# A change to a kernel

A Trainium2 kernel in Tile. Each change is traced through the code before it is run; then its result is given, and at the end why.

## The inputs

From the reference program:

~~~python
kernel_name = 'mk_gnn_ffn_d4_gnn_r16_bab3b4'
~~~

The reference program's inputs, by name, type and shape:

~~~text
x: float32 [625, 512]
src: int32 [20000]
dst: int32 [20000]
edge_attr_4: float32 [20000, 4]
edge_attr_8: float32 [20000, 8]
L0_gnn_W1: float32 [512, 512]
L0_gnn_b1: float32 [512]
L0_gnn_W2: float32 [512, 512]
L0_gnn_b2: float32 [512]
L0_ffn_Ws: float32 [512, 8]
L0_ffn_bs: float32 [8]
L0_ffn_W1: float32 [8, 512, 128]
L0_ffn_b1: float32 [8, 128]
L0_ffn_W2: float32 [8, 128, 512]
L0_ffn_b2: float32 [8, 512]
L1_gnn_W_up0: float32 [128, 128]
L1_gnn_W_up1: float32 [128, 128]
L1_gnn_W_mlp1: float32 [8, 64]
L1_gnn_W_mlp2: float32 [64, 64]
L1_gnn_W_mlp3: float32 [64, 64]
L1_gnn_W_mlp4: float32 [64, 512]
L1_gnn_W_out0: float32 [256, 128]
L1_gnn_W_out1: float32 [256, 128]
L1_ffn_W1: float32 [128, 512]
L1_ffn_b1: float32 [128]
L1_ffn_W2: float32 [128, 128]
L1_ffn_b2: float32 [128]
L1_ffn_W3: float32 [512, 128]
L1_ffn_b3: float32 [512]
L2_gnn_W: float32 [512, 1024]
L2_gnn_b: float32 [512]
L2_ffn_W_ih: float32 [4, 2048, 512]
L2_ffn_W_hh: float32 [4, 2048, 512]
L2_ffn_b_ih: float32 [4, 2048]
L2_ffn_b_hh: float32 [4, 2048]
L2_ffn_W_sel: float32 [4, 1536]
L2_ffn_b_sel: float32 [4]
L3_gnn_W_l: float32 [512, 512]
L3_gnn_b_l: float32 [512]
L3_gnn_W_r: float32 [512, 512]
L3_gnn_gamma: float32 [512]
L3_gnn_beta: float32 [512]
L3_ffn_w_q: float32 [512, 512]
L3_ffn_keys: float32 [8, 256, 2, 32]
L3_ffn_weight_down_embed: float32 [4096, 512]
L3_ffn_weight_up_embed: float32 [4096, 512]
~~~

## The kernel

This version passes the check below. Parts that the changes do not touch are left out, as marked.

~~~python
import math
from contextlib import ExitStack
import concourse.bass as bass
import concourse.tile as tile
from concourse import mybir
from concourse.bass import ds
from concourse.masks import make_identity
from concourse._compat import with_exitstack
F32 = mybir.dt.float32
BF16 = mybir.dt.bfloat16
F16 = mybir.dt.float16
I32 = mybir.dt.int32
# ... lines 13 to 19 left out
DVE = mybir.EngineType.DVE
# ... lines 21 to 27 left out
EG = 4
# ... lines 29 to 34 left out
def kernel_body(ctx: ExitStack, tc: tile.TileContext, a: dict, out: bass.AP):
# ... lines 36 to 91 left out
    with tc.tile_pool(name="ab1", bufs=1) as ab1:
# ... lines 93 to 117 left out
        with tc.tile_pool(name="abw", bufs=2) as abw, \
                tc.tile_pool(name="abps0", bufs=1, space=PSUM) as psum:
# ... lines 120 to 154 left out
        with tc.tile_pool(name="ab", bufs=1) as ab, \
                tc.tile_pool(name="abps", bufs=1, space=PSUM) as abps:
# ... lines 157 to 169 left out
            with tc.tile_critical(), ExitStack() as sems:
                te, ac, ve = nc.tensor, nc.scalar, nc.vector
                p2d, d2p, p2e, e2p, p2a, a2p = (
                    sems.enter_context(nc.semaphore(f"ab_{n}"))
                    for n in ("p2d", "d2p", "p2e", "e2p", "p2a", "a2p"))
                def take(engine, sem, n):
                    engine.wait_ge(sem, n).then_inc(sem, -n)
# ... lines 177 to 188 left out
                ve.sem_inc(p2d, EG)
                for i in range(NT):
                    name, only, cur, end = loop(ve, "d", i)
                    nc.br(name, engines=only)
                    with nc.body(name, valid_engines=only):
                        j = ve.snap(cur, min_val=0, max_val=EJ - EG)
                        for v in range(EG):
                            ve.tensor_scalar(hd[v], nodes[:, tok(i)], dst_f[:, ds(j + v, 1)], None,
                                             ALU.is_equal).wait_op(p2d, v + 1, "sem-ge")
# ... lines 198 to 207 left out
                def layers(ends):
                    for k in ends:
                        out_ = (h1, h2, h3w[:, ds(ac.snap(o3, min_val=0, max_val=LAST), 2 * P)])[k]
                        ac.activation(out_, hid[k], AF.Silu, scale=s2 if k else s1).wait_op(
                            p2a, 3 - k, "sem-ge").then_inc(a2p, 1)
# ... lines 213 to 216 left out
                ac.sem_inc(a2p, 3)
                ac.sem_inc(e2p, 2)
# ... lines 219 to 234 left out
                def layer(k):
                    rhs = (ea8[:, ds(te.snap(at, min_val=0, max_val=LAST), 2 * P)], h1, h2)[k]
                    te.matmul(hid[k], (wm1, wm2, wm3)[k], rhs, start=True, stop=True).wait_op(
                        a2p, 2 if k == 2 else 3, "sem-ge").then_inc(p2a, 1)
# ... lines 239 to 241 left out
                for i in range(NT):
# ... lines 243 to 247 left out
                    with nc.body(name, valid_engines=only):
                        for v in range(EG):
                            for k, part in enumerate(parts):
                                mm = te.matmul(acc[i % 2][k][:, 0:part.stop - part.start], hd[v],
                                               hs[v][:, part], start=False, stop=False)
                                if k == 0:
                                    mm.wait_op(d2p, v + 1, "sem-ge")
                            mm.then_inc(p2d, 1)
# ... lines 256 to 269 left out
        with tc.tile_pool(name="abps2", bufs=2, space=PSUM) as psum:
# ... lines 271 to 278 left out
    with tc.tile_pool(name="w0", bufs=1) as w0:
# ... lines 280 to 299 left out
        with tc.tile_pool(name="l0", bufs=1) as l0, tc.tile_pool(name="l0w", bufs=2) as l0w, \
                tc.tile_pool(name="l0ps", bufs=2, space=PSUM) as psum:
# ... lines 302 to 378 left out
    with tc.tile_pool(name="l1", bufs=1) as l1:
# ... lines 380 to 394 left out
        with tc.tile_pool(name="l1u", bufs=1) as l1u, tc.tile_pool(name="l1uw", bufs=2) as l1uw, \
                tc.tile_pool(name="l1ups", bufs=2, space=PSUM) as psum:
# ... lines 397 to 413 left out
        with tc.tile_pool(name="ed", bufs=1) as ed, \
                tc.tile_pool(name="eacc", bufs=1, space=PSUM) as eacc:
# ... lines 416 to 429 left out
            with tc.tile_critical(), ExitStack() as sems:
                te, ac, ve, gp = nc.tensor, nc.scalar, nc.vector, nc.gpsimd
                TURN = (0, 2, 1, 3)
                h3w = h3T.rearrange("p g e -> p (g e)")
                def semaphore(name):
                    return sems.enter_context(nc.semaphore(f"l1_{name}"))
                def take(engine, sem, n):
                    engine.wait_ge(sem, n).then_inc(sem, -n)
                p2d_t, p2d_s, p2a, p2e, e2p, a2p, a2p_h, d2a, d2p, d2d, d2g, g2g, g2d_arm = (semaphore(n) for n in (
                    "p2d_t", "p2d_s", "p2a", "p2e", "e2p", "a2p", "a2p_h", "d2a", "d2p", "d2d", "d2g", "g2g", "g2d_arm"))
                g2d = [semaphore(f"g2d{v}") for v in range(EG)]
# ... lines 441 to 447 left out
                ve.sem_inc(d2g, EG)
                for v in range(EG):
                    gp.inc_swdge_sem([g2d[v]], [16], mode="add")
                for i in range(NT):
                    name, only, cur, end = loop(gp, "g", i)
                    nc.br(name, engines=only)
                    with nc.body(name, valid_engines=only):
                        j = gp.snap(cur, min_val=0, max_val=EJ - EG)
                        for v in range(EG):
                            gp.tensor_copy(who[:, v:v + 1], src_i[:, ds(j + TURN[v], 1)]).wait_op(
                                d2g, v + 1, "sem-ge").then_inc(g2g, 1)
                            take(gp, g2g, 1)
                            gp.inc_swdge_sem([g2d[v]], [16], mode="sub")
                            gp.sem_inc(g2d_arm, 1)
                            gp.indirect_dma_start(
                                out=se[v].rearrange("p m v -> p (m v)"), out_offset=None, in_=up,
                                in_offset=bass.IndirectOffsetOnAxis(ap=who[:, v:v + 1],
                                                                    axis=0)).then_inc(g2d[v], 16)
# ... lines 466 to 469 left out
                for i in range(NT):
                    name, only, cur, end = loop(ve, "d", i)
                    nc.br(name, engines=only)
                    with nc.body(name, valid_engines=only):
                        j = ve.snap(cur, min_val=0, max_val=EJ - EG)
                        for v in range(EG):
# ... lines 476 to 478 left out
                            ve.tensor_scalar(hot[b], nodes[:, tok(i)],
                                             dst_f[:, ds(j + TURN[v], 1)], None, ALU.is_equal).wait_op(p2d_s, v + 1, "sem-ge")
                            take(ve, g2d_arm, 1)
                            ve.wait_ge(g2d[v], 16)
                            ve.tensor_scalar(d1, se[v][:, 1, :], y[1], None, ALU.mult).then_inc(
                                d2d, 1)
                            ve.scalar_tensor_tensor(d2, se[v][:, 2, :], y[2], d1, ALU.mult,
                                                    ALU.add).wait_op(
                                d2d, 3 * v + 1, "sem-ge").then_inc(d2d, 1)
                            ve.tensor_tensor(
                                aw[b], tp[v][:, 0:256].rearrange("p (k v) -> p k v", k=2),
                                se[v][:, 0:1, :].to_broadcast([P, 2, 128]), ALU.mult).wait_op(
                                p2d_t, v + 1, "sem-ge").then_inc(d2a, 1)
                            ve.scalar_tensor_tensor(d3, se[v][:, 3, :], y[3], d2, ALU.mult,
                                                    ALU.add).wait_op(
                                d2d, 3 * v + 2, "sem-ge").then_inc(d2d, 1)
                            ve.scalar_tensor_tensor(
                                msg[b][1][:, 1:4, :],
                                tp[v][:, 256:384].unsqueeze(1).to_broadcast([P, 3, 128]), y[0],
                                se[v][:, 1:4, :], ALU.mult, ALU.mult).then_inc(d2g, 1)
                            ve.tensor_tensor(msg[b][1][:, 0, :], tp[v][:, 384:512], d3,
                                             ALU.mult).wait_op(
                                d2d, 3 * v + 3, "sem-ge").then_inc(d2p, 1)
# ... lines 502 to 507 left out
                cg, less_g = ac.alloc_register("l1_cols"), ac.alloc_register("l1_less")
# ... lines 509 to 514 left out
                ac.sem_inc(e2p, 2)
                for i in range(NT):
# ... lines 517 to 520 left out
                    with nc.body(name, valid_engines=only):
                        j = ac.snap(cur, min_val=0, max_val=EJ - EG)
                        for v in range(EG):
# ... lines 524 to 530 left out
                            for m in range(4):
                                last = ac.activation(msg[b][0][:, m, :], aw[b][:, min(m, 1), :],
                                                     AF.Copy, scale=ea4[:, m, ds(j + TURN[v], 1)])
                                if m == 0:
                                    last.wait_op(d2a, v + 1, "sem-ge")
                            last.then_inc(a2p, 1)
# ... lines 537 to 549 left out
                def radial(v):
# ... lines 551 to 553 left out
                    if v == 0:
                        mm.wait_op(a2p_h, 1, "sem-ge")
                    mm.then_inc(p2d_t, 1)
                def sums(i, v, n):
                    for k in range(2):
# ... lines 559 to 561 left out
                        mm.wait_op(d2p if k else a2p, n, "sem-ge").then_inc(p2d_s if k else p2a, 1)
                te.sem_inc(p2d_s, 2)
                te.sem_inc(p2a, 2)
# ... lines 565 to 603 left out
        with tc.tile_pool(name="l1ow", bufs=2) as l1ow, \
                tc.tile_pool(name="l1ops", bufs=2, space=PSUM) as psum:
# ... lines 606 to 624 left out
    with tc.tile_pool(name="w2", bufs=1) as w2:
# ... lines 626 to 628 left out
        with tc.tile_pool(name="rk", bufs=1) as rk, tc.tile_pool(name="rkw", bufs=3) as rkw:
# ... lines 630 to 651 left out
            with tc.tile_pool(name="rkps0", bufs=1, space=PSUM) as psum:
# ... lines 653 to 674 left out
            df, big = (rk.tile([128, steps], F32, name=n) for n in ("df", "big"))
            cnt = rk.tile([128, 1], F32, name="moved")
            flag = rk.tile([1, 1], I32, name="flag")
            with tc.tile_pool(name="rkps", bufs=1, space=PSUM) as psum:
# ... lines 679 to 681 left out
                with tc.tile_critical(), ExitStack() as sems:
                    te, ac, ve = nc.tensor, nc.scalar, nc.vector
                    three = [PE, mybir.EngineType.Activation, DVE]
                    class Channel:
                        def __init__(self, name, reader):
                            self.sem = sems.enter_context(nc.semaphore(name))
                            self.reader, self.n = reader, 0
                        def mark(self, ins):
                            ins.then_inc(self.sem, 1)
                            self.n += 1
                            return self, self.n
                    def after(ins, token):
                        return ins.wait_op(token[0].sem, token[1], "sem-ge") if token else ins
# ... lines 695 to 699 left out
                    a2p, p2a, p2d, d2a, a2d, d2p, d2d = channels
# ... lines 701 to 705 left out
                    with nc.body("rk_sweep", valid_engines=three):
                        ready = [None] * 3
                        for old, new in ((vs[0], vs[1]), (vs[1], vs[0])):
# ... lines 709 to 715 left out
                            for s in range(4):
# ... lines 717 to 746 left out
                                elif s == 3:
# ... lines 748 to 755 left out
                                    for ch in chunks:
# ... lines 757 to 760 left out
                                        ready[ch] = d2a.mark(wait(ve, t))
# ... lines 762 to 772 left out
                        d2p.mark(wait(ve, dd))
                        ready = d2a.mark(wait(ve, dd))
# ... lines 775 to 780 left out
            with tc.tile_pool(name="rkps2", bufs=2, space=PSUM) as psum:
# ... lines 782 to 797 left out
        with tc.tile_pool(name="l2", bufs=1) as l2, tc.tile_pool(name="l2w", bufs=2) as l2w, \
                tc.tile_pool(name="l2ps", bufs=2, space=PSUM) as psum:
# ... lines 800 to 820 left out
        with tc.tile_pool(name="gxk", bufs=1) as gxk:
            nT = gxk.tile([128, NC, N], F32, name="nT")
            with tc.tile_pool(name="gxn", bufs=1) as gxn, \
                    tc.tile_pool(name="gxps0", bufs=2, space=PSUM) as psum:
# ... lines 825 to 827 left out
            with tc.tile_pool(name="gxw", bufs=2) as gxw, \
                    tc.tile_pool(name="gxps", bufs=3, space=PSUM) as psum:
# ... lines 830 to 862 left out
        M, CH = 12, 4
        LC = (N - 1) // M
        Q0 = LC // CH // 2
        with tc.tile_pool(name="ls", bufs=1) as ls, \
                tc.tile_pool(name="lsps", bufs=1, space=PSUM) as psum:
            xr = ls.tile([128, 8 * LC], F32, name="xr")
# ... lines 869 to 871 left out
            wsel = ls.tile([128, 8, 8], F32, name="wsel")
            nc.sync.dma_start(wsel, a["L2_ffn_W_selhc"])
            ringv = ls.tile([128, 128 * M * CH + 4 * CH], F32, name="ring")
            ring = ringv[:, 0:128 * M * CH].rearrange("p (h c m r b) -> p h c m r b", h=2, c=16,
                                                      m=M, b=4)
            NS = LC // CH
            seen = ls.tile([128, NS * 8 * M], F32, name="seen")
            nc.vector.memset(seen, 1e6)
            now = ls.tile([128, 8 * M], F32, name="now")
            nc.vector.memset(now, 2e6)
            cc = ls.tile([128, 8 * M + 1], F32, name="cc")
            cs = cc[:, 1:8 * M + 1].rearrange("p (k m two) -> p k m two", k=4, two=2)[:, :, :, 0]
            ff = ls.tile([128, 8 * M], F32, name="ff")
            nc.vector.memset(ff, 0.0)
            h = ls.tile([128, 4, M], F32, name="h")
            hm = ls.tile([128, 4, 4, M], F32, name="hm")
            col = {n: ls.tile([128, w], F32, name=n) for n, w in
                   (("tig", 256), ("tf", 128), ("to", 128), ("txi", 256), ("txf", 256),
                    ("ui", 8 * M), ("uf", 8 * M), ("gig", 8 * M), ("gf", 4 * M), ("go", 4 * M),
# ... lines 891 to 898 stand in the diff
            ix_f = ls.tile([M, 1], F32, name="ix_f")
            mdv = ls.tile([M, 5 * M + 1], F32, name="md")
            md = mdv[:, 0:4 * M].rearrange("p (c m) -> p c m", m=M)
            nc.vector.memset(mdv, 0.0)
            nc.vector.tensor_copy(mdv[:, 4 * M:5 * M], ident[0:M, 0:M])
            nc.vector.tensor_copy(mdv[:, 5 * M:5 * M + 1], ident[0:M, 0:1])
            cells = ls.tile([1, 1], F32, name="cells")
            W1 = 5 * M + 1
            wj = ls.tile([1, W1], F32, name="wj")
            wtab = ls.tile([1, 4 * W1], F32, name="wtab")
            nc.vector.memset(wtab, 0.0)
# ... lines 910 to 915 left out
            wc = ls.tile([1, W1], F32, name="wc")
            nc.vector.tensor_copy(wc, wtab[:, 0:W1])
            hs = ls.tile([128, 4, M], F32, name="hs")
            tick = ls.tile([1, 1], F32, name="tick")
            nc.vector.memset(hs, 0.0)
            state = ls.tile([128, 2, 4, M], F32, name="state")
            df, dq, dr = (ls.tile([128, 8 * M], F32, name=n) for n in ("df", "dq", "dr"))
            ind = ls.tile([128, M + 1], F32, name="ind")
            nc.vector.memset(ind, 0.0)
            awake = ls.tile([128, M], F32, name="awake")
            nc.vector.memset(awake, 1.0)
            flag = ls.tile([1, 1], F32, name="flag")
            cell = ls.tile([M, 4, M], F32, name="cell")
# ... lines 929 to 931 left out
            mbv = psum.tile([128, 5 * M + 1], F32, name="mb")
            mb = mbv[:, 0:4 * M].rearrange("p (c m) -> p c m", m=M)
            up = mbv[:, 4 * M:5 * M].bitcast(I32).unsqueeze(1).to_broadcast([128, 4, M])
# ... lines 935 to 942 left out
            zero = ls.tile([1, 512], BF16, name="zero")
            nc.vector.memset(zero, 0.0)
            g0 = ls.tile([128, 4, 4], F32, name="g0")
            nc.sync.dma_start(g0, gx[:, 0:4, 0, :])
            c0, h0 = ls.tile([128, 4], F32, name="c0"), ls.tile([128, 4], F32, name="h0")
            s3 = [ls.tile([128, 4], F32, name=f"s3{i}") for i in range(3)]
            nc.scalar.activation(s3[0], g0[:, 0, :], AF.Sigmoid)
            nc.scalar.activation(s3[1], g0[:, 1, :], AF.Tanh)
            nc.vector.tensor_tensor(c0, s3[0], s3[1], ALU.mult)
            nc.scalar.activation(s3[1], c0, AF.Tanh)
            nc.scalar.activation(s3[2], g0[:, 3, :], AF.Sigmoid)
            nc.vector.tensor_tensor(h0, s3[1], s3[2], ALU.mult)
            nc.gpsimd.memset(hall, 0.0)
            nc.vector.tensor_copy(hall[:, 0, :], h0)
            nc.vector.tensor_copy(cs, c0.unsqueeze(2).to_broadcast([128, 4, M]))
            nc.vector.tensor_copy(h, h0.unsqueeze(2).to_broadcast([128, 4, M]))
            with tc.tile_critical(), ExitStack() as sems:
                def semaphore(name):
# ... lines 961 to 974 stand in the diff
                    else:
                        engine.br_ne(go_on, 0, on_true=first, on_false=end)
                te = nc.tensor
                at, left, any_r, hot_r, go_on, test = (te.alloc_register(f"ls_{n}") for n in (
                    "at", "left", "any", "hot", "go_on", "test"))
                none = 0x4B000000
                only = [PE]
                def gates(c, lhs, dst, o, w, ks, first, last):
                    mms = []
                    for k in ks:
                        for j in range(4):
# ... lines 986 to 991 left out
                te.reg_mov(at, 8 * CH * Q0)
                te.reg_mov(left, CH)
# ... lines 994 to 999 left out
                def logits(of_h):
                    if not of_h:
                        step = te.snap(at, min_val=0, max_val=8 * (LC - 1))
                        te.matmul(pl, ident[:, 0:M], xr[:, ds(step, 8)], start=True, stop=False)
                    for k in range(4):
# ... lines 1005 to 1007 left out
                        if k == 0:
                            mm.wait_op(d2p_h if of_h else a2p, 1, "sem-ge")
                    return mm
                def new_hot(engine, hot, most, test):
                    engine.reg_mov(hot, 0)
                    for c, bit in ((1, 7), (2, 11), (3, 15)):
                        engine.reg_alu(test, most, bit, ALU.logical_shift_right)
                        engine.reg_alu(test, test, 1, ALU.bitwise_and)
                        engine.reg_alu(test, test, c, ALU.mult)
                        engine.reg_add(hot, hot, test)
                def most_of(engine, most, cells_r):
                    engine.reg_alu(most, cells_r, (7 - M // 2) * 0x1111, ALU.add)
                    engine.reg_alu(most, most, 0x8888, ALU.bitwise_and)
                te.br_ne(left, 0, on_true="ls_step", on_false="ls_end")
# ... lines 1022 to 1024 left out
                with nc.body("ls_h", valid_engines=only):
                    logits(True).then_inc(p2d, 1)
# ... lines 1027 to 1031 left out
                for c in (1, 0, 2, 3):
                    with nc.body(f"ls_hot{c}", valid_engines=only):
                        gates(c, h, pig, 0, 256, (0, 1), True, False)
                        te.matmul(mbv, ones[0:M, :], mdv, start=True, stop=True).wait_op(
                            d2p_m, 1, "sem-ge").then_inc(p2d, 1)
                        gates(c, h, pig, 0, 256, (2, 3), True, True)[-1].then_inc(p2d, 1)
                        te.reg_load(any_r, cells.bitcast(I32)).wait_op(d2p_f, 1, "sem-ge")
# ... lines 1039 to 1063 left out
                with nc.body("ls_close", valid_engines=only):
                    others(False).then_inc(p2d_x, 1)
                    te.br_eq(hot_r, 1, on_true="ls_rest1", on_false="ls_back0")
                for c, nxt in ((0, "ls_back2"), (2, "ls_rest3")):
                    with nc.body(f"ls_back{c}", valid_engines=only):
                        te.br_eq(hot_r, c, on_true=f"ls_rest{c}", on_false=nxt)
                for c in (1, 0, 2, 3):
                    with nc.body(f"ls_rest{c}", valid_engines=only):
                        for dst, o in ((pf, 256), (po, 384)):
                            mms = gates(c, hm[:, c], dst, o, 128, range(4), True, True)
                            if o == 256:
                                mms[0].wait_op(d2p_o, 1, "sem-ge")
                            mms[-1].then_inc(p2d, 1)
                        te.br("ls_next")
                with nc.body("ls_next", valid_engines=only):
                    for sem in (d2p_h, d2p_m, d2p_f, d2p_o, a2p):
                        take(te, sem, 1)
                    te.reg_add(at, at, 8)
                    te.reg_add(left, left, -1)
                    te.br_eq(left, 1, on_true="ls_count", on_false="ls_near")
                with nc.body("ls_count", valid_engines=only):
                    te.wait_ge(g2p_e, 1)
                    te.matmul(pcnt, ones[:, 0:1], ind, start=True, stop=True).wait_op(
                        d2p_h, 1, "sem-ge")
                    for i in range(2):
                        te.matmul(pm[:, i:i + 1], ind[:, i:i + M], ones[:, 0:1], start=True,
                                  stop=True)
                    take(te, g2p_e, 1)
                    te.br("ls_near")
                with nc.body("ls_near", valid_engines=only):
                    te.br_eq(left, 0, on_true="ls_chunk", on_false="ls_step")
                with nc.body("ls_chunk", valid_engines=only):
                    te.reg_mov(left, CH)
                    most_of(te, test, any_r)
                    te.br_eq(test, 0, on_true="ls_wrap", on_false="ls_new")
# ... lines 1099 to 1101 left out
                with nc.body("ls_wrap", valid_engines=only):
                    te.br_lt(at, 8 * LC, on_true="ls_mid", on_false="ls_pass")
                with nc.body("ls_mid", valid_engines=only):
                    logits(False)
                    te.reg_load(go_on, flag.bitcast(I32)).wait_op(d2p_h, 1, "sem-ge")
                    te.br_eq(go_on, 0, on_true="ls_end0", on_false="ls_h")
                with nc.body("ls_pass", valid_engines=only):
                    te.reg_mov(at, 0)
                    te.reg_load(go_on, flag.bitcast(I32)).wait_op(d2p_e, 1, "sem-ge")
                    take(te, d2p_e, 1)
                    te.br_eq(go_on, 0, on_true="ls_end1", on_false="ls_step")
                with nc.body("ls_end0", valid_engines=only):
                    te.matmul(pl, h[:, 3, :], wsel[:, 3, :], start=False, stop=True)
                    te.br("ls_end")
                with nc.body("ls_end1", valid_engines=only):
# ... lines 1117 to 1125 stand in the diff
                    n = 0
                def mark(ins):
                    ins.then_inc(d2d, 1)
                    Count.n += 1
                    return Count.n
                def after(ins, n, sem=None):
                    return ins.wait_op(sem or d2d, n, "sem-ge")
                def gv(t, g=2):
                    return t.rearrange("p (g b m) -> p g b m", g=g, m=M)
                def tv(t, g=2):
                    return t.rearrange("p (g b r) -> p g b r", g=g, r=32)[:, :, :, 0:M]
                def hot_input(o, g):
# ... lines 1138 to 1146 stand in the diff
                ve.reg_mov(on_v, 1)
                ve.reg_mov(own_v, 1)
                ve.reg_mov(left_v, CH)
                take(ve, filled_v, 1)
                ve.br_ne(on_v, 0, on_true="ls_v", on_false="ls_vend")
                with nc.body("ls_v", valid_engines=only_v):
                    Count.n = 1
                    n = mark(after(ve.max(mx, pl), 1, p2d))
                    n = mark(after(ve.max_index(ix, mx, pl), n))
                    n = mark(after(ve.tensor_copy(ix_f, ix[:, 0:1]), n))
                    after(ve.scalar_tensor_tensor(
                        md, cell, ix_f, mdv[:, 4 * M:5 * M].unsqueeze(1).to_broadcast([M, 4, M]),
                        ALU.is_equal, ALU.mult), n).then_inc(d2p_m, 1)
                    after(ve.scalar_tensor_tensor(wj, mbv[0:1], 1.0, wc, ALU.mult, ALU.mult,
                                                  accum_out=cells), 2, p2d).then_inc(d2p_f, 1)
# ... lines 1162 to 1170 stand in the diff
                def last_gates(f_input, o_input):
                    n = mark(after(ve.transpose(col["tf"], pf[:, 0:128]), 4, p2d))
                    after(ve.tensor_tensor(gv(col["gf"], 1), tv(col["tf"], 1), f_input(), ALU.add),
                          n).then_inc(d2a, 1)
                    mark(after(ve.tensor_tensor(cc[:, 2:8 * M + 1:2], col["si"], col["tg"],
                                                ALU.mult), 3, a2d))
                    n = mark(after(ve.transpose(col["to"], po[:, 0:128]), 5, p2d))
                    ve.wait_ge(d2d, n)
                    after(ve.tensor_tensor_scan(cc[:, 0:8 * M], ff, cc[:, 1:8 * M + 1], 0.0,
                                                ALU.mult, ALU.add), 4, a2d).then_inc(d2a, 1)
                    ve.tensor_tensor(gv(col["go"], 1), tv(col["to"], 1), o_input(),
                                     ALU.add).then_inc(d2a, 1)
                with nc.body("ls_va", valid_engines=only_v):
                    n = mark(after(ve.transpose(col["tig"], pig[:, 0:256]), 3, p2d))
# ... lines 1185 to 1200 stand in the diff
                    n = mark(after(ve.transpose(col["txi"], px[:, 0:256]), 1, p2d_x))
# ... lines 1202 to 1215 stand in the diff
                    after(ve.tensor_tensor(h, *flat, ALU.mult), 1, a2d).then_inc(d2p_h, 1)
# ... lines 1217 to 1227 stand in the diff
                with nc.body("ls_vl", valid_engines=only_v):
                    take(ve, s2d_e, 1)
                    take(ve, g2d_e, 1)
                    take(ve, a2d_e, 1)
                    ve.tensor_reduce(flag, pcnt, AX.X, ALU.add)
                    ve.scalar_tensor_tensor(
                        mdv[:, 4 * M:5 * M],
                        pm[:, ds(ve.snap(own_v, min_val=0, max_val=1), 1)].to_broadcast([M, M]),
                        0.0, mdv[:, 4 * M:5 * M], ALU.is_gt, ALU.mult)
                    ve.tensor_copy(awake, mbv[:, 4 * M:5 * M])
                    ve.reg_mov(own_v, 1)
                    ve.br("ls_vh")
                with nc.body("ls_vh", valid_engines=only_v):
                    new_h().then_inc(d2a, 1)
                    ve.br_eq(left_v, 0, on_true="ls_chunk_v", on_false="ls_v")
                with nc.body("ls_chunk_v", valid_engines=only_v):
                    ve.wait_ge(d2d, 1).then_inc(d2a_e, 1)
                    for sem in (d2g_e, d2s_e):
                        ve.sem_inc(sem, 1)
                    ve.reg_load(on_v, flag.bitcast(I32))
                    ve.reg_mov(left_v, CH)
                    most_of(ve, any_v, any_v)
                    ve.br_eq(any_v, 0, on_true="ls_turn", on_false="ls_new_v")
                with nc.body("ls_new_v", valid_engines=only_v):
                    new_hot(ve, hot_v, any_v, ring_v)
                    ve.tensor_copy(wc, wtab[:, ds(ve.snap(hot_v, min_val=0, max_val=3) * W1, W1)])
# ... lines 1254 to 1262 stand in the diff
                    ve.wait_ge(a2d_e, 1)
                    Count.n = 1
                    for i, state_of in enumerate((h, cs)):
                        n = mark(ve.copy_predicated(state[:, i], up, state_of))
                    n = mark(ve.tensor_copy(mdv[:, 4 * M:5 * M], ident[0:M, 0:M]))
                    ve.wait_ge(d2d, n)
                    for i, (state_of, first) in enumerate(((h, h0), (cs, c0))):
                        mark(ve.tensor_copy(state_of[:, :, 1:M], state[:, i, :, 0:M - 1]))
                        n = mark(ve.tensor_copy(state_of[:, :, 0:1], first.unsqueeze(2)))
                    ve.wait_ge(d2d, n).then_inc(d2p_e, 1)
                    ve.sem_inc(d2d, 1 - n)
                    ve.reg_mov(t_v, 0)
                    ve.reg_mov(own_v, guess_v)
                    ve.reg_mov(guess_v, 0)
                    ve.br("ls_go_v")
                with nc.body("ls_go_v", valid_engines=only_v):
                    ve.br_ne(on_v, 0, on_true="ls_v", on_false="ls_vend")
                nc.switch_bb("ls_vend")
                ac = nc.scalar
                on_a, t_a, less_a = (ac.alloc_register(f"ls_a{n}") for n in range(3))
                def step_h():
                    return hallv[:, ds(ac.snap(t_a, min_val=0, max_val=LC - 1), 1)].rearrange(
                        "p r b m -> p (r b) m")
                ac.reg_mov(t_a, CH * Q0)
                only_a = [mybir.EngineType.Activation]
                ac.sem_inc(a2p, 1)
                ac.sem_inc(a2d_e, 1)
                ac.sem_inc(a2g_e, 1)
                nc.br("ls_a", engines=only_a)
                with nc.body("ls_a", valid_engines=only_a):
                    for u in range(CH):
                        ac.activation(col["si"], col["gig"][:, 0:4 * M], AF.Sigmoid).wait_op(
                            d2a, 5 * u + 1, "sem-ge")
                        ac.activation(col["tg"], col["gig"][:, 4 * M:8 * M], AF.Tanh).then_inc(
                            a2d, 1)
                        ac.activation(ff[:, 1:8 * M:2], col["gf"], AF.Sigmoid).wait_op(
                            d2a, 5 * u + 2, "sem-ge").then_inc(a2d, 1)
                        ac.activation(col["tc"], cc[:, 1:8 * M + 1:2], AF.Tanh).wait_op(
                            d2a, 5 * u + 3, "sem-ge").then_inc(a2p, 1)
                        ac.activation(col["so"], col["go"], AF.Sigmoid).wait_op(
                            d2a, 5 * u + 4, "sem-ge").then_inc(a2d, 1)
                        ac.activation(step_h(), hs, AF.Identity).wait_op(
                            d2a, 5 * u + 5, "sem-ge").then_inc(a2a, 1)
                        ac.reg_add(t_a, t_a, 1)
                        ac.reg_alu(less_a, t_a, LC, ALU.is_lt)
                        ac.reg_alu(t_a, t_a, less_a, ALU.mult)
                        ac.activation(hs, step_h(), AF.Identity).wait_op(
                            a2a, u + 1, "sem-ge").then_inc(a2d, 1)
                    take(ac, a2a, CH)
                    take(ac, d2a, 5 * CH)
                    take(ac, d2a_e, 1)
                    take(ac, g2a_e, 1)
                    nv = now.rearrange("p (s k m) -> p s k m", s=2, m=M)
                    ac.activation(nv[:, 0], h, AF.Identity)
                    ac.activation(nv[:, 1], cs, AF.Identity).then_inc(a2a_e, 1)
                    ac.wait_ge(a2a_e, 1).then_inc(a2g_e, 1)
                    ac.sem_inc(a2d_e, 1)
                    take(ac, a2a_e, 1)
                    ac.reg_load(on_a, flag.bitcast(I32))
                    ac.br_ne(on_a, 0, on_true="ls_a", on_false="ls_aend")
                nc.switch_bb("ls_aend")
# ... lines 1324 to 1398 stand in the diff
                only_s = [mybir.EngineType.SP]
                gxv = gx[:, :, 1:N, :].rearrange("p c (m r) b -> p c m (r b)", m=M)
                def fill(half, r):
                    for c in range(16):
# ... lines 1403 to 1409 stand in the diff
                sy.reg_mov(next_s, 4 * CH * (Q0 + 1))
                sy.reg_mov(on_s, 1)
                sy.br_ne(on_s, 0, on_true="ls_s1", on_false="ls_send")
                for half in (1, 0):
                    with nc.body(f"ls_s{half}", valid_engines=only_s):
                        fill(half, sy.snap(next_s, min_val=0, max_val=4 * (LC - CH)))
                        sy.reg_add(next_s, next_s, 4 * CH)
                        sy.br_lt(next_s, 4 * LC, on_true=f"ls_sw{half}", on_false=f"ls_sz{half}")
                    with nc.body(f"ls_sz{half}", valid_engines=only_s):
# ... lines 1419 to 1425 stand in the diff
                nc.switch_bb("ls_send")
    with tc.tile_pool(name="l3", bufs=1) as l3:
        wl = l3.tile([128, NC, D], F32, name="wl")
        nc.sync.dma_start(wl, a["L3_gnn_W_lT"].rearrange("(c p) d -> p c d", p=128))
        wr = l3.tile([128, NC, D], F32, name="wr")
        nc.sync.dma_start(wr, a["L3_gnn_W_rT"].rearrange("(c p) d -> p c d", p=128))
        bgb = l3.tile([128, 3, NC], F32, name="bgb")
        for i, name in enumerate(("b_l", "gamma", "beta")):
            nc.sync.dma_start(bgb[:, i, :], a[f"L3_gnn_{name}c"])
        wq = l3.tile([128, NC, D], F32, name="wq")
        nc.sync.dma_start(wq, a["L3_ffn_w_q"].rearrange("(c p) d -> p c d", p=128))
# ... lines 1437 to 1442 left out
        with tc.tile_pool(name="l3g", bufs=1) as l3g, tc.tile_pool(name="l3w", bufs=2) as l3w, \
                tc.tile_pool(name="l3ps", bufs=2, space=PSUM) as psum:
# ... lines 1445 to 1462 left out
            for c in range(NC):
                cols = slice(c * 128, (c + 1) * 128)
                for i, (o, w) in enumerate(HALVES):
# ... lines 1466 to 1489 left out
        with tc.tile_pool(name="pr", bufs=1) as pr, tc.tile_pool(name="prw", bufs=2) as prw, \
                tc.tile_pool(name="prps", bufs=2, space=PSUM) as psum:
# ... lines 1492 to 1605 left out
~~~

## The check

Each version is built for the chip and then run in the instruction-level simulator with its race detector on. The run must end, and the outputs must be finite and agree with the reference within bounds. A version can fail by a data race, a semaphore race, a deadlock, NaN or inf, wrong values, a read of memory that it has not written, or a refusal by the build. The simulator fills memory that was never written with NaN and refuses most reads of bytes that still belong to an earlier tile. Tile gives a tile its slot at its first write; tiles of one tag take their slots in the order in which the code first writes them, while other ready work may be reordered; a deadlock over slots is found when the kernel is built.

## Change 1, to the kernel above

~~~diff
--- before.py
+++ after.py
@@ -891,8 +891,8 @@
                     ("si", 4 * M), ("tg", 4 * M), ("tc", 4 * M), ("so", 4 * M))}
             mbx = ls.tile([128, 4, M], F32, name="mbx")
             hot_m = ls.tile([128, M], F32, name="hot_m")
-            gm = ls.tile([128, 4, 4, 4, M], F32, name="gm")
-            g2 = ls.tile([128, 2, 8 * M], F32, name="g2")
+            gm = ls.tile([128, 4, 16 * M], F32, name="gm")
+            g2 = ls.tile([128, 2, 16 * M], F32, name="g2")
             gs = ls.tile([128, 16 * M], F32, name="gs")
             mx = ls.tile([M, 8], F32, name="mx")
             ix = ls.tile([M, 8], U32, name="ix")
@@ -961,14 +961,13 @@
                     return sems.enter_context(nc.semaphore(f"ls_{name}"))
                 def take(engine, sem, n):
                     engine.wait_ge(sem, n).then_inc(sem, -n)
-                p2d, d2a, a2d, d2d, a2p, d2g, g2d, g2g, p2d_x, a2a = (semaphore(n) for n in (
-                    "p2d", "d2a", "a2d", "d2d", "a2p", "d2g", "g2d", "g2g", "p2d_x", "a2a"))
+                p2d, d2a, a2d, d2d, a2p, g2g, p2d_x, a2a = (semaphore(n) for n in (
+                    "p2d", "d2a", "a2d", "d2d", "a2p", "g2g", "p2d_x", "a2a"))
                 d2p_h, d2p_m, d2p_f, d2p_o = (semaphore(f"d2p_{n}") for n in "hmfo")
                 d2p_e, d2a_e, d2g_e, d2s_e, s2d_e, g2d_e, a2d_e, a2g_e, a2a_e, g2p_e, g2a_e = (
                     semaphore(f"{n}_e") for n in ("d2p", "d2a", "d2g", "d2s", "s2d", "g2d", "a2d",
                                                   "a2g", "a2a", "g2p", "g2a"))
-                freed, filled, filled_v, landed = (semaphore(n) for n in (
-                    "freed", "filled", "filled_v", "landed"))
+                filled_v, landed = (semaphore(n) for n in ("filled_v", "landed"))
                 def back(engine, go_on, half, first, second, end):
                     if half == 0:
                         engine.br_eq(go_on, 0, on_true=end, on_false=second)
@@ -1117,9 +1116,12 @@
                     te.br("ls_end")
                 nc.switch_bb("ls_end")
                 ve = nc.vector
-                hot_v, on_v, t_v, left_v, any_v, half_v, ring_v, own_v, guess_v = (
-                    ve.alloc_register(f"ls_v{n}") for n in range(9))
+                hot_v, on_v, t_v, left_v, any_v, half_v, ring_v, own_v, guess_v, at_v = (
+                    ve.alloc_register(f"ls_v{n}") for n in range(10))
                 only_v = [DVE]
+                of_cell = [mb[:, c].unsqueeze(1).unsqueeze(1).to_broadcast([128, 4, 4, M])
+                           for c in range(4)]
+                gm4 = gm.rearrange("p c (g b m) -> p c g b m", g=4, m=M)
                 hallv = hall[:, 1:N, :].rearrange("p (m r) b -> p r b m", m=M)
                 GW = M * CH * 4
                 class Count:
@@ -1138,9 +1140,13 @@
                     r = ve.snap(ring_v, min_val=0, max_val=GW * 28 + 4 * (CH - 1)) + o * GW
                     return ringv[:, ds(r, g * GW)].rearrange(
                         "p (g m r b) -> p g r b m", g=g, m=M, b=4)[:, :, 0]
+                def cell_input(c):
+                    r = ve.snap(at_v, min_val=0, max_val=GW * 16 + 4 * (CH - 1)) + c * 4 * GW
+                    return ringv[:, ds(r, 4 * GW)].rearrange(
+                        "p (g m r b) -> p g r b m", g=4, m=M, b=4)[:, :, 0]
                 for sem, n in ((d2p_h, 1), (d2d, 1), (a2d, 2)):
                     ve.sem_inc(sem, n)
-                for r in (hot_v, half_v, ring_v):
+                for r in (hot_v, half_v, ring_v, at_v):
                     ve.reg_mov(r, 0)
                 ve.reg_mov(t_v, CH * Q0)
                 ve.reg_mov(guess_v, 1)
@@ -1162,9 +1168,8 @@
                     ve.tensor_tensor(hm, h.unsqueeze(1).to_broadcast([128, 4, 4, M]),
                                      mb.unsqueeze(2).to_broadcast([128, 4, 4, M]),
                                      ALU.mult).then_inc(d2p_o, 1)
-                    take(ve, g2d, 2)
-                    n = mark(ve.tensor_copy(mbx, mb))
-                    ve.wait_ge(d2d, n).then_inc(d2g, 1)
+                    n = mark(ve.memset(tick, 0.0))
+                    ve.wait_ge(d2d, n)
                     ve.reg_load(any_v, cells.bitcast(I32))
                     ve.br_eq(any_v, none, on_true="ls_va", on_false="ls_vo")
                     begun = Count.n
@@ -1185,16 +1190,21 @@
                     after(ve.tensor_tensor(gv(col["gig"]), tv(col["tig"]), hot_input(0, 2), ALU.add),
                           n).then_inc(d2a, 1)
                     last_gates(lambda: hot_input(2, 1), lambda: hot_input(3, 1))
-                    ve.sem_inc(d2d, begun + 10 - Count.n)
+                    ve.sem_inc(d2d, begun + 17 - Count.n)
                     ve.br("ls_vt")
                 with nc.body("ls_vo", valid_engines=only_v):
                     Count.n = begun
+                    n = mark(ve.tensor_copy(mbx, mb))
+                    for c in range(4):
+                        m = mark(ve.tensor_tensor(gm4[:, c], cell_input(c), of_cell[c], ALU.mult))
+                    ve.wait_ge(d2d, n)
                     mark(ve.tensor_copy(hot_m, mbx.rearrange("p c m -> p (c m)")[:, ds(ve.snap(
                         hot_v, min_val=0, max_val=3) * M, M)]))
                     hot = hot_m.unsqueeze(1).unsqueeze(1).to_broadcast([128, 2, 4, M])
                     n = mark(after(ve.transpose(col["tig"], pig[:, 0:256]), 3, p2d))
                     n = mark(after(ve.tensor_tensor(gv(col["ui"]), tv(col["tig"]), hot, ALU.mult), n))
-                    ve.wait_ge(g2d, 1)
+                    m = mark(after(ve.tensor_tensor(g2, gm[:, 0:2], gm[:, 2:4], ALU.add), m))
+                    n = mark(after(ve.tensor_tensor(gs, g2[:, 0], g2[:, 1], ALU.add), m))
                     n = mark(after(ve.tensor_tensor(col["ui"], col["ui"], gs[:, 0:8 * M], ALU.add),
                                    n))
                     ve.wait_ge(d2d, n)
@@ -1202,14 +1212,13 @@
                     after(ve.tensor_tensor(gv(col["gig"]), tv(col["txi"]), gv(col["ui"]), ALU.add),
                           n).then_inc(d2a, 1)
                     n = mark(ve.transpose(col["txf"], px[:, 256:512]))
-                    ve.wait_ge(g2d, 2)
                     u = mark(after(ve.tensor_tensor(
                         gv(col["uf"]), tv(col["txf"]), gv(gs[:, 8 * M:16 * M]), ALU.add), n))
                     ve.wait_ge(d2d, u)
                     last_gates(lambda: gv(col["uf"][:, 0:4 * M], 1),
                                lambda: gv(col["uf"][:, 4 * M:8 * M], 1))
                     take(ve, p2d_x, 1)
-                    assert Count.n == begun + 10, Count.n - begun
+                    assert Count.n == begun + 17, Count.n - begun
                     ve.br("ls_vt")
                 flat = [col[q].rearrange("p (b m) -> p b m", m=M) for q in ("so", "tc")]
                 def new_h():
@@ -1217,11 +1226,12 @@
                     ve.memset(tick, 0.0).then_inc(d2d, 1)
                     return after(ve.copy_predicated(hs, up, h), 1)
                 with nc.body("ls_vt", valid_engines=only_v):
-                    Count.n = begun + 10
+                    Count.n = begun + 17
                     take(ve, a2d, 4)
                     take(ve, p2d, 5)
                     take(ve, d2d, Count.n)
                     ve.reg_add(ring_v, ring_v, 4)
+                    ve.reg_add(at_v, at_v, 4)
                     ve.reg_add(left_v, left_v, -1)
                     ve.reg_add(t_v, t_v, 1)
                     ve.br_eq(left_v, 0, on_true="ls_vl", on_false="ls_vh")
@@ -1254,9 +1264,9 @@
                     ve.br("ls_turn")
                 with nc.body("ls_turn", valid_engines=only_v):
                     ve.reg_alu(half_v, half_v, 1, ALU.bitwise_xor)
-                    ve.reg_alu(ring_v, half_v, 16 * GW, ALU.mult)
-                    ve.reg_alu(any_v, hot_v, 4 * GW, ALU.mult)
-                    ve.reg_add(ring_v, ring_v, any_v)
+                    ve.reg_alu(at_v, half_v, 16 * GW, ALU.mult)
+                    ve.reg_alu(ring_v, hot_v, 4 * GW, ALU.mult)
+                    ve.reg_add(ring_v, ring_v, at_v)
                     take(ve, filled_v, 1)
                     ve.br_eq(t_v, LC, on_true="ls_pass_v", on_false="ls_go_v")
                 with nc.body("ls_pass_v", valid_engines=only_v):
@@ -1324,75 +1334,44 @@
                 gp = nc.gpsimd
                 on_g, s_g, less_g = (gp.alloc_register(f"ls_g{n}") for n in range(3))
                 only_g = [mybir.EngineType.Pool]
-                gp.sem_inc(g2d, 2)
-                gp.sem_inc(g2d_e, 1)
                 gp.reg_mov(s_g, (Q0 - 1) * 8 * M)
                 gp.reg_mov(on_g, 1)
-                gp.br_ne(on_g, 0, on_true="ls_g0", on_false="ls_gend")
-                for half in range(2):
-                    with nc.body(f"ls_g{half}", valid_engines=only_g):
-                        take(gp, filled, 1)
-                        n = 0
-                        for u in range(CH):
-                            for g in range(2):
-                                for q in range(2):
-                                    ins = gp.tensor_tensor(
-                                        gm[:, :, 2 * g + q],
-                                        ring[:, half, 2 * g + q::4, :, u, :].rearrange(
-                                            "p c m b -> p c b m"),
-                                        mbx.unsqueeze(2).to_broadcast([128, 4, 4, M]),
-                                        ALU.mult)
-                                    ins.wait_op(d2g, u + 1, "sem-ge").then_inc(g2g, 1)
-                                gv = gm[:, :, 2 * g:2 * g + 2].rearrange(
-                                    "p c g b m -> p c (g b m)")
-                                gp.tensor_tensor(g2, gv[:, 0:2], gv[:, 2:4], ALU.add).wait_op(
-                                    g2g, n + 2, "sem-ge").then_inc(g2g, 1)
-                                gp.tensor_tensor(
-                                    gs[:, g * 8 * M:(g + 1) * 8 * M], g2[:, 0], g2[:, 1],
-                                    ALU.add).wait_op(g2g, n + 3, "sem-ge").then_inc(g2d, 1)
-                                n += 3
-                            old = seen[:, ds(gp.snap(s_g, min_val=0, max_val=(NS - 1) * 8 * M),
-                                             8 * M)] if u < 2 else None
-                            def tt(out, x, y, op, m=None):
-                                ins = gp.tensor_tensor(out, x, y, op)
-                                if m is not None:
-                                    ins.wait_op(g2g, m, "sem-ge")
-                                ins.then_inc(g2g, 1)
-                            awk = awake.unsqueeze(1).to_broadcast([128, 8, M])
-                            if u == 0:
-                                take(gp, a2g_e, 1)
-                                tt(df, now, old, ALU.subtract)
-                                tt(dq, now, now, ALU.mult)
-                                gp.tensor_scalar(dq, dq, 2.0 ** -41, 2.0 ** -41, ALU.mult,
-                                                 ALU.add).wait_op(g2g, n + 2, "sem-ge").then_inc(
-                                    g2g, 1)
-                                tt(df, df, df, ALU.mult)
-                                tt(df, df, dq, ALU.subtract, n + 4)
-                                gp.tensor_scalar(dq, df, 0.0, None, ALU.is_gt).wait_op(
-                                    g2g, n + 5, "sem-ge").then_inc(g2g, 1)
-                                for i, w in enumerate((4 * M, 2 * M, M)):
-                                    tt(dq[:, 0:w], dq[:, 0:w], dq[:, w:2 * w], ALU.add, n + 6 + i)
-                                tt(ind[:, 1:M + 1], dq[:, 0:M], awake, ALU.mult, n + 9)
-                                n += 10
-                                gp.wait_ge(g2g, n).then_inc(g2p_e, 1)
-                            if u == 1:
-                                dr3, old3, now3 = (t.rearrange("p (k m) -> p k m", m=M) for t in (
-                                    dr, old, now))
-                                tt(dr3, old3, awk, ALU.mult)
-                                tt(old, old, dr, ALU.subtract, n + 1)
-                                tt(dr3, now3, awk, ALU.mult, n + 2)
-                                tt(old, old, dr, ALU.add, n + 3)
-                                n += 4
-                                gp.wait_ge(g2g, n).then_inc(g2a_e, 1)
-                                gp.reg_add(s_g, s_g, 8 * M)
-                                gp.reg_alu(less_g, s_g, NS * 8 * M, ALU.is_lt)
-                                gp.reg_alu(s_g, s_g, less_g, ALU.mult)
-                        gp.wait_ge(g2g, n).then_inc(g2g, -n)
-                        gp.sem_inc(freed, 1)
-                        take(gp, d2g, CH)
-                        take(gp, d2g_e, 1)
-                        gp.reg_load(on_g, flag.bitcast(I32)).then_inc(g2d_e, 1)
-                        back(gp, on_g, half, "ls_g0", "ls_g1", "ls_gend")
+                gp.br_ne(on_g, 0, on_true="ls_g", on_false="ls_gend")
+                with nc.body("ls_g", valid_engines=only_g):
+                    old = seen[:, ds(gp.snap(s_g, min_val=0, max_val=(NS - 1) * 8 * M), 8 * M)]
+                    def tt(out, x, y, op, m=None):
+                        ins = gp.tensor_tensor(out, x, y, op)
+                        if m is not None:
+                            ins.wait_op(g2g, m, "sem-ge")
+                        ins.then_inc(g2g, 1)
+                    take(gp, a2g_e, 1)
+                    tt(df, now, old, ALU.subtract)
+                    tt(dq, now, now, ALU.mult)
+                    gp.tensor_scalar(dq, dq, 2.0 ** -41, 2.0 ** -41, ALU.mult, ALU.add).wait_op(
+                        g2g, 2, "sem-ge").then_inc(g2g, 1)
+                    tt(df, df, df, ALU.mult)
+                    tt(df, df, dq, ALU.subtract, 4)
+                    gp.tensor_scalar(dq, df, 0.0, None, ALU.is_gt).wait_op(
+                        g2g, 5, "sem-ge").then_inc(g2g, 1)
+                    for i, w in enumerate((4 * M, 2 * M, M)):
+                        tt(dq[:, 0:w], dq[:, 0:w], dq[:, w:2 * w], ALU.add, 6 + i)
+                    tt(ind[:, 1:M + 1], dq[:, 0:M], awake, ALU.mult, 9)
+                    gp.wait_ge(g2g, 10).then_inc(g2p_e, 1)
+                    awk = awake.unsqueeze(1).to_broadcast([128, 8, M])
+                    dr3, old3, now3 = (t.rearrange("p (k m) -> p k m", m=M) for t in (dr, old, now))
+                    tt(dr3, old3, awk, ALU.mult)
+                    tt(old, old, dr, ALU.subtract, 11)
+                    tt(dr3, now3, awk, ALU.mult, 12)
+                    tt(old, old, dr, ALU.add, 13)
+                    gp.reg_add(s_g, s_g, 8 * M)
+                    gp.reg_alu(less_g, s_g, NS * 8 * M, ALU.is_lt)
+                    gp.reg_alu(s_g, s_g, less_g, ALU.mult)
+                    gp.wait_ge(g2g, 14).then_inc(g2a_e, 1)
+                    gp.wait_ge(g2g, 14).then_inc(g2d_e, 1)
+                    take(gp, g2g, 14)
+                    take(gp, d2g_e, 1)
+                    gp.reg_load(on_g, flag.bitcast(I32))
+                    gp.br_ne(on_g, 0, on_true="ls_g", on_false="ls_gend")
                 nc.switch_bb("ls_gend")
                 sy = nc.sync
                 on_s, next_s = sy.alloc_register("ls_on_s"), sy.alloc_register("ls_next_s")
@@ -1403,7 +1382,6 @@
                         sy.dma_start(ring[:, half, c].rearrange("p m r b -> p m (r b)"),
                                      gxv[:, c, :, ds(r, 4 * CH)]).then_inc(landed, 16)
                     take(sy, landed, 16 * 16)
-                    sy.sem_inc(filled, 1)
                     sy.sem_inc(filled_v, 1)
                 sy.sem_inc(s2d_e, 1)
                 fill(0, 4 * CH * Q0)
@@ -1419,7 +1397,6 @@
                         sy.reg_mov(next_s, 0)
                         sy.br(f"ls_sw{half}")
                     with nc.body(f"ls_sw{half}", valid_engines=only_s):
-                        take(sy, freed, 1)
                         take(sy, d2s_e, 1)
                         sy.reg_load(on_s, flag.bitcast(I32)).then_inc(s2d_e, 1)
                         back(sy, on_s, 1 - half, "ls_s1", "ls_s0", "ls_send")
~~~

### Trace

1. Hunks, in order.
 - `gm` becomes `[128, 4, 16 * M]` (same bytes); `g2` becomes `[128, 2, 16 * M]`.
 - Semaphores `d2g`, `g2d`, `freed`, `filled` go.
 - DVE gains `at_v`, `of_cell` (views of PSUM `mb`), `gm4` and `cell_input`.
 - `ls_v`: `take(ve, g2d, 2)` and the `mbx` copy with its `d2g` increment become a marked memset of `tick`.
 - `ls_va` padding goes from 10 to 17.
 - `ls_vo` gains the `mbx` copy, four products, `g2` and `gs`, and loses two `g2d` waits.
 - `ls_vt` and `ls_turn` step and set `at_v`.
 - Pool becomes one loop `ls_g` per chunk; the initial `g2d_e` goes, and its increment moves before the flag read.
 - SP loses `filled` and `freed`.

2. Shapes and addresses. M=12, CH=4, so GW=192. `ringv` holds 128*48+16 = 6160 elements: 32 blocks of 192 and a pad of 16.
 - `cell_input(c)` starts at `at_v + c*768` and covers 768. Its largest end is 3072+12+2304+768 = 6156, inside 6160.
 - `p (g m r b) -> p g r b m` with g=4, m=12, b=4 gives r=4; `[:, :, 0]` leaves [128,4,4,12].
 - Old Pool code took blocks `2 * g + q::4`, so cell c and gate j were block 4c+j. The new start 4c*GW with four consecutive blocks is the same set. `at_v + 4` moves r by one, since b=4.
 - The slack elements of the last slice are not selected by r=0, so the unwritten pad is not read.

3. Operand legality. Each product has `ring` in SBUF, `mb[:, c]` in PSUM and `gm4` in SBUF, all fp32. The Trainium skill's PSUM page allows VectorE at most one tensor input from PSUM; here it is one. The three free dims match the form already used by `hm`. All operands start at partition 0, so no two SBUF inputs differ in quadrant. `g2` grows by 192*4 = 768 bytes per partition, small.

4. Values. `g2` = gm[0:2]+gm[2:4], then `gs` = g2[0]+g2[1]: the same pairing as Pool's. `gs` is ordered (g b m), so `gs[:, 0:8*M]` holds gates 0 and 1, and the rest gates 2 and 3, as before.

5. The `d2d` count. It holds 1 when `ls_v` starts. max 2, max_index 3, `ix_f` 4, memset 5: `begun` = 5. In `ls_vo`:
 - `mbx` 6 (n=6); products 7 to 10 (m=10); wait 6; `hot_m` 11.
 - transpose 12; `ui` 13, waiting 12; `g2` 14, waiting 10; `gs` 15, waiting 14.
 - `ui` add 16, waiting 15; wait 16; `txi` 17; `gig` waits 17; `txf` 18; `uf` 19, waiting 18.
 - `last_gates`: `tf` 20, `cc` 21, `to` 22.

 22-5 = 17, so the assert holds. `ls_va`: transpose 6, then 7, 8, 9; `sem_inc` adds 22-9 = 13. `take(ve, d2d, Count.n)` in `ls_vt` removes 22 on either path.

6. Do same-engine reads all have waits? The vector page warns that DRAIN does not order a read after a write. `hot_m` reads `mbx` behind wait 6. `ui` reads `hot_m` (11) behind 12, a later increment of the same in-order queue. `g2` waits for the last product, `gs` for `g2`, the `ui` add for `gs`. `uf` reads `gs`, long past 15. Every read-after-write has a number.

7. Does removing the `mbx` copy from `ls_v` unprotect `reg_load(any_v, cells...)`? The new memset is issued after the `wj` instruction that writes `cells`, and `ve.wait_ge(d2d, n)` with n=5 stands before the load. VectorE is strict FIFO, so the role is kept. The `tick` rewrite follows the `new_h` memset, whose increment is within the value 3 that the `ix_f` copy waits for (initial 1, max 2, max_index 3). On the `ls_va` path nobody reads `mbx`.

8. `mb` is now read later in the step, while PE runs `others` and the remaining gates. Could PE's next `te.matmul(mbv, ...)` meet those reads in the bank? It waits `d2p_m`, raised by the next step's `md` instruction. Before that, DVE passes `take(ve, d2d, Count.n)`, which needs marks 7 to 10. The chain product, d2d, take, `md`, `d2p_m`, matmul orders them. Some PSUM tile lines are left out, but by the language two live tiles never share a bank.

9. Does SP overwrite the ring under DVE with `freed` gone? Half 0 is read in chunk 1. SP fills half 1 in `ls_s1`, then `ls_sw1` takes `d2s_e`, raised in `ls_chunk_v`, after the `take` of `d2d` in `ls_vt` of the last step. All products of the chunk are complete. Half 0 is then refilled and `filled_v` raised after `landed` reaches 256; DVE takes it in `ls_turn`. No Pool reader of `ring` remains, so dropping `filled` is consistent.

10. Indices. First chunk: all of `hot_v`, `half_v`, `ring_v`, `at_v` are 0. At each turn `at_v = half*3072` and `ring_v = hot*768 + at_v`. `new_hot` uses `ring_v` as scratch only before the turn rewrites it. At a snap `at_v` is at most 3072+12 = 3084, equal to the stated bound.

11. Pool's `g2g`: df 1, dq 2, scalar 3 (waits 2), square 4, difference 5 (waits 4), compare 6 (waits 5), folds 7, 8, 9 (wait 6, 7, 8), `ind` 10 (waits 9). The square reads df, written at 1, behind the scalar's wait for 2. Then `dr` 11, `old` 12 (waits 11), `dr` 13 (waits 12), `old` 14 (waits 13), and `take(gp, g2g, 14)` returns it to 0. The GpSimd page's warning about cores running apart is met by these waits. `old` is snapped before `s_g` moves.

12. Is `flag` raced, with `g2d_e` now raised before the Pool flag load? Chunk 1: Pool raises `g2d_e`, then waits `d2g_e`. DVE takes `g2d_e` in `ls_vl`, writes `flag`, and raises `d2g_e`; Pool loads `flag` and branches on it. DVE's write in chunk 2 needs the second `g2d_e`, which Pool raises after that branch. So load 1 precedes write 2, and no initial increment is needed. The `awake` write in `ls_vl` likewise follows g2g 14, Pool's last `awake` read.

13. Deadlock? Pool 1 starts on ACT's initial `a2g_e`. It gives `g2p_e` for `ls_count`, `g2a_e` for ACT and `g2d_e` for `ls_vl`; none of these waits for the chunk's end. ACT then writes `now` after `g2a_e` and raises `a2g_e` for Pool 2. `d2g_e` comes from `ls_chunk_v`. Each count is taken once per chunk and cannot rise twice before its take: Pool 2 needs `d2g_e` 1, which follows PE's count step and `ls_vl`. On flag 0 Pool leaves through `ls_gend`.

14. Leftover names: `freed`, `filled`, `g2d` and `d2g` have no printed use in this section; PE lines 1039 to 1063 are left out. DVE's total register use cannot be formed.

15. No fault found. The riskiest new access is the DVE read of `mb` in the products, late in the step; `take(ve, d2d, Count.n)` ahead of the next `d2p_m` closes it. Next is the early `g2d_e`, closed by the load and branch before Pool's next round. The forecast is that it will pass, with remaining doubt on unseen lines and register space.

Verdict before the run: it passes the check (chance of passing: 85 in 100).

### Result

The version passed the check.

## Why change 1 passed

A near version failed with a data race:

~~~text
RaceCondition: Single-core race (core 0)
READ(cells_4059) without proper synchronization with prior op WRITE(cells_4059) which is DVE instruction #2226, but this READ is only synchronized with DVE instructions through #2225.
Prior Instruction I-4519 : DVE TensorScalarPtr wait:S[ls_p2d]>=2 out=[dt.float32@wj_4060_set:[[61, 1], [1, 61]], dt.float32@cells_4059_set:[[1, 1], [1, 1]]] in=[dt.float32@mb_4096_set:[[61, 1], [1, 61]], 1, dt.float32@wc_4079_set:[[61, 1], [1, 61]]] op0=AluOpType.mult reverse0=False op1=AluOpType.mult reverse1=False apply_transpose=False is_tensor_scalar_addr=False is_scalar_tensor_tensor=True is_tensor_tensor_scan=False negate_second_output=False  update:S[ls_d2p_f]++1
[cut]
~~~

From that version to this one:

~~~diff
--- before.py
+++ after.py
@@ -1169,4 +1169,6 @@
                                      mb.unsqueeze(2).to_broadcast([128, 4, 4, M]),
                                      ALU.mult).then_inc(d2p_o, 1)
+                    n = mark(ve.memset(tick, 0.0))
+                    ve.wait_ge(d2d, n)
                     ve.reg_load(any_v, cells.bitcast(I32))
                     ve.br_eq(any_v, none, on_true="ls_va", on_false="ls_vo")
~~~

The place most easily broken is the scalar read in `ls_v`. `ve.reg_load(any_v, cells.bitcast(I32))` reads the `accum_out=cells` result of the `wj` instruction, whose own update goes to `d2p_f`, for PE. The change moves `mbx`'s copy into `ls_vo`, and with it the mark whose wait had covered the load in the earlier kernel: `n = mark(ve.tensor_copy(mbx, mb))` and `ve.wait_ge(d2d, n)`.

Here `n = mark(ve.memset(tick, 0.0))` replaces it. It brings `d2d` to 5 and stands behind `wj` in VectorE's strict FIFO, so `ve.wait_ge(d2d, n)` returns only after `cells` is written.

The near version lacks just those two lines. Its message names the write, #2226, with `update:S[ls_d2p_f]++1`: that is `wj`. The reader is cut; it is likely the DVE `reg_load`, since PE's load waits on `d2p_f`. Sync through #2225 fits: `wj` waits `p2d` 2, from a matmul that waits on `md`'s `d2p_m`.

The deciding rule is in the Trainium skill's PSUM page: the sequencer waits for earlier instructions to be dispatched, not completed. The message applies it to this pair.

The ring, `mb` and `flag` orders hold through `d2s_e`, the `take` of `d2d`, and `g2d_e` with `d2g_e`.

The trace in hindsight. The forecast was right. Step 7 decided it: it asked whether removing the `mbx` copy exposed `reg_load(any_v, cells...)` and closed that with the memset's mark and the wait for 5, exactly the lines the near version lacks. One detail is false, in step 12: `g2g` 14 is `tt(old, old, dr, ALU.add, 13)`, which does not read `awake`; Pool's last `awake` read is the one marked 13, `tt(dr3, now3, awk, ALU.mult, 12)`. Mark 14 waits for 13, so that step's conclusion holds. The recount agrees: `begun` 5, `ls_vo` ending at 22, a difference of 17, `g2g` 14, ring end 6156 of 6160. Step 9 speaks only of the products; the `hot_input` reads of `ls_va` are closed too, by `ve.wait_ge(d2d, 1)` in `ls_chunk_v` before `d2s_e` is raised. Step 14 rested on left-out PE lines and an unformed register total; the pass settles both for the build and the simulator. The chip was not run.

To carry over. When an instruction whose mark is waited on moves to another branch, list everything that wait also covered, especially a sequencer `reg_load` of an earlier instruction's output, and check that a completion wait still stands before it.
